# A change to a kernel

A Trainium2 kernel in raw Bass. Each change is traced through the code before it is run; then its result is given, and at the end why.

## The inputs

From the reference program:

~~~python
kernel_name = 'mk_xattn_seq_d2_seqx_r4_f62b4f'
~~~

The reference program's inputs, by name, type and shape:

~~~text
x: float32 [8, 256, 512]
ctx_2048: float32 [8, 256, 512]
mask_1x1xSxS2_fc1: float32 [1, 1, 256, 256]
mask_Bx1xSxS2_ff1: float32 [8, 1, 256, 256]
L0_xattn_ln1_s: float32 [512]
L0_xattn_ln1_b: float32 [512]
L0_xattn_w_qkv: float32 [512, 1536]
L0_xattn_b_qkv: float32 [1536]
L0_xattn_w_ao: float32 [512, 512]
L0_xattn_b_ao: float32 [512]
L0_xattn_ln2_s: float32 [512]
L0_xattn_ln2_b: float32 [512]
L0_xattn_w_q: float32 [512, 512]
L0_xattn_b_q: float32 [512]
L0_xattn_w_kv: float32 [512, 1024]
L0_xattn_b_kv: float32 [1024]
L0_xattn_w_co: float32 [512, 512]
L0_xattn_b_co: float32 [512]
L0_xattn_ln3_s: float32 [512]
L0_xattn_ln3_b: float32 [512]
L0_xattn_w1: float32 [512, 2048]
L0_xattn_b1: float32 [2048]
L0_xattn_w2: float32 [2048, 512]
L0_xattn_b2: float32 [512]
L1_xattn_ln1_w: float32 [512]
L1_xattn_ln1_b: float32 [512]
L1_xattn_ln2_w: float32 [512]
L1_xattn_ln2_b: float32 [512]
L1_xattn_maa_x: float32 [512]
L1_xattn_maa_w1: float32 [512, 160]
L1_xattn_maa_w2: float32 [5, 32, 512]
L1_xattn_maa_stack: float32 [1, 5, 512]
L1_xattn_time_decay: float32 [512]
L1_xattn_td_w1: float32 [512, 64]
L1_xattn_td_w2: float32 [64, 512]
L1_xattn_u: float32 [32, 16, 1]
L1_xattn_Wr: float32 [512, 512]
L1_xattn_Wk: float32 [512, 512]
L1_xattn_Wv: float32 [512, 512]
L1_xattn_Wg: float32 [512, 512]
L1_xattn_Wo: float32 [512, 512]
L1_xattn_gn_w: float32 [512]
L1_xattn_gn_b: float32 [512]
L1_xattn_ffn_maa_k: float32 [512]
L1_xattn_ffn_maa_r: float32 [512]
L1_xattn_Wfk: float32 [512, 512]
L1_xattn_Wfr: float32 [512, 512]
L1_xattn_Wfv: float32 [512, 512]
~~~

## The kernel

This version passes the check below. Parts that the changes do not touch are left out, as marked.

~~~python
from contextlib import ExitStack
import concourse.bass as bass
from concourse import mybir
F32 = mybir.dt.float32
ALU = mybir.AluOpType
ACT = mybir.ActivationFunctionType
AX_X = mybir.AxisListType.X
P = 128
BATCH, SEQ, DM = 8, 256, 512
TT = SEQ // P
CG = DM // P
NH, HD = 16, 32
# ... lines 13 to 21 left out
MIX = 5
MIX_RANK = 32
DECAY_RANK = 64
# ... lines 25 to 28 left out
V_PARTS = 4
V_ROWS = HS // V_PARTS
class Tally:
    def __init__(self, sem, per, unit=1, by=None):
        self.sem, self.per, self.unit, self.by = sem, per, unit, by
# ... lines 34 to 41 left out
def attention_block(nc, sems, T, keep, x2_dram, x3_dram):
    with ExitStack() as ctx:
        def sb(name, *shape):
            return ctx.enter_context(nc.sbuf_tensor("a_" + name, list(shape), F32))
        def sem(name):
            return sems.enter_context(nc.semaphore("a_" + name))
# ... lines 48 to 81 left out
        S = psum("S", HPG, TT * SEQ)
# ... lines 83 to 111 left out
        weights_in = sem("weights_in")
# ... lines 113 to 194 left out
        N_WEIGHT_DMAS, N_BIAS_DMAS = 4, 2
# ... lines 196 to 207 left out
        def _(sp):
# ... lines 209 to 307 left out
            for name, tile in (("w_ao", w_ao), ("w_q", w_q), ("w_kv", w_kv), ("w_co", w_co)):
                sp.dma_start(tile[:, :, :], T[name].rearrange("(c p) n -> p c n", p=P)).then_inc(weights_in, 16)
# ... lines 310 to 392 left out
        def _(pe):
            pe.wait_ge(consts_made, 2)
            class Filler:
# ... lines 396 to 410 left out
                def turn(self, name, k, src):
                    bank, full = self.claim(name, k)
                    for c in range(2):
                        for a in range(TT):
                            col = (2 * (k % 2) + c) * P
                            last = nc.tensor.transpose(bank[:, c * SEQ + a * P:c * SEQ + (a + 1) * P],
                                                       src[:, a * DM + col:a * DM + col + P], ident[:, :])
                    last.then_inc(full, 1)
                def project_T(self, name, k, w, col, actT, reads=None):
                    bank, full = self.claim(name, k, reads)
# ... lines 421 to 425 left out
                    last.then_inc(full, 1)
                def project(self, name, a, w, col, actT, reads=None):
                    bank, full = self.claim(name, a, reads)
# ... lines 429 to 431 left out
                    last.then_inc(full, 1)
# ... lines 433 to 472 left out
                def ff1(self, i):
                    w1 = self.ff_weights(1, i // 2)
                    bank, full = self.claim("f1", i, ("hT3", 1, 0) if i == 0 else None)
                    for m in range(2):
                        col = (2 * (i % 2) + m) * P
# ... lines 478 to 480 left out
                    last.then_inc(full, 1)
                def ff2(self, i):
# ... lines 483 to 486 left out
                    bank, full = self.claim(name, k, ("f1", 2 * quarter + 1, earlier) if a == 0 else None)
# ... lines 488 to 490 left out
                    last.then_inc(full, 1)
            def scores(quad, masked=None):
# ... lines 493 to 498 left out
                for a in range(TT):
                    for j in range(HPG):
                        rows = slice(j * HD, (j + 1) * HD)
                        last = nc.tensor.matmul(S[:, j, a * SEQ:(a + 1) * SEQ], qT[rows, at, g, a * P:(a + 1) * P],
                                                kT[rows, at, g, :], start=True, stop=True)
# ... lines 504 to 531 left out
            def iteration(t):
# ... lines 533 to 589 left out
                if self_ and not cross:
                    pe.wait_ge(weights_in, 16 * N_WEIGHT_DMAS)
# ... lines 592 to 659 left out
        def _(dve):
# ... lines 661 to 668 left out
            def ln_apply(d, st, src):
# ... lines 670 to 672 left out
                for a in range(TT):
                    last = nc.vector.tensor_scalar(h[:, a * DM:(a + 1) * DM], src[:, a * DM:(a + 1) * DM],
                                                   meanvar[:, a, 0:1], rstd[:, a:a + 1], ALU.subtract, ALU.mult)
                last.then_inc(h_made[st].sem, 1)
            def take_q(d, name, at, bias, k):
                dve.wait_ge(*g_filled(d, name, k))
                for m in range(2):
                    last = nc.vector.tensor_scalar(qT[:, at, 2 * k + m, :], g_bank(name, k)[:, m * SEQ:(m + 1) * SEQ],
                                                   vec[:, vi[bias], 2 * k + m:2 * k + m + 1], None, ALU.add)
# ... lines 682 to 686 left out
            def take_self_out(d, k, xc_read):
# ... lines 688 to 692 left out
                nc.vector.tensor_tensor(x[:, k * DM:(k + 1) * DM], g_bank("ao", k)[:, :],
                                        xb[:, k * DM:(k + 1) * DM], ALU.add).then_inc(g_taken["self", "dve"].sem, 1)
                dve.wait_ge(*g_emptied(d, "ao", k))
                ln_half("self", x, k)
            def take_cross_out(d, k):
# ... lines 698 to 701 left out
                nc.vector.tensor_tensor(xo[:, k * DM:(k + 1) * DM], g_bank("co", k)[:, :],
                                        xc[:, k * DM:(k + 1) * DM], ALU.add).then_inc(g_taken["out", "dve"].sem, 1)
            def take_context(quad):
                at, g, d = quad
                dve.wait_ge(o_full[at].sem, o_full[at].at(d, g + 1))
                nc.vector.tensor_scalar(ctxT[:, at, g, :], O[:, 0:SEQ], vec[:, vi["b_v2" if at else "b_v1"], g:g + 1],
                                        None, ALU.add).then_inc(o_taken[at].sem, 1)
            def mask_scores(quad):
                at, g, d = quad
                dve.wait_ge(s_full[at].sem, s_full[at].at(d, g + 1))
                for pair in range(2):
                    last = nc.vector.scalar_tensor_tensor(out=score[:, 2 * pair:2 * pair + 2, :], in0=S[:, 2 * pair:2 * pair + 2, :],
                                                          scalar=-SCORE_SCALE,
                                                          in1=mask[:, at:at + 1, :].to_broadcast([P, 2, TT * SEQ]),
                                                          op0=ALU.mult, op1=ALU.mult)
                last.then_inc(s_taken[at].sem, 1)
            def find_lows(quad):
# ... lines 719 to 721 left out
                for j in range(HPG):
                    for a in range(TT):
                        sc = score[:, j, a * SEQ:(a + 1) * SEQ]
                        last = nc.vector.tensor_tensor_reduce(sc, sc, fill[:, at, a * SEQ:(a + 1) * SEQ], 1.0, 3.0e38,
                                                              ALU.add, ALU.min, low[:, HPG * g + j, a:a + 1])
# ... lines 727 to 733 left out
            def take_ff2(i):
# ... lines 735 to 742 left out
                nc.vector.tensor_tensor(y, g_bank(name, k)[:, :], y, ALU.add)\
                    .then_inc(g_taken[G_TILES[place[name][k]][0], "dve"].sem, 1)
            def fill_mask(at):
                return nc.vector.tensor_scalar(fill[:, at, :], mask[:, at, :], -MASKED, MASKED, ALU.mult, ALU.add)
# ... lines 747 to 880 left out
        def _(act):
# ... lines 882 to 887 left out
            def take_T(d, name, k, dst, scale, bias):
                act.wait_ge(*g_filled(d, name, k))
                bank = g_bank(name, k)
                if scale is None and bias is None:
                    last = nc.scalar.activation(dst[:, 2 * k:2 * k + 2, :].rearrange("p c t -> p (c t)"),
                                                bank[:, :], ACT.Copy)
                else:
                    for m in range(2):
                        c = 2 * k + m
                        last = nc.scalar.activation(dst[:, c, :], bank[:, m * SEQ:(m + 1) * SEQ], ACT.Identity,
# ... lines 898 to 1020 left out
def vectors_b(T):
    for f in range(MIX):
        T[f"stack{f}"] = T["maa_stack"][0, f, :]
    T["u_flat"] = T["u"].rearrange("h s a -> (h s a)")
    T["vecs_b"] = ["m_ln1_w", "m_ln1_b", "m_ln2_w", "m_ln2_b", "maa_x", "time_decay", "u_flat", "gn_w", "gn_b",
                   "ffn_maa_k", "ffn_maa_r", "ln3_s", "ln3_b"] + [f"stack{f}" for f in range(MIX)]
def recurrent_block(nc, sems, T, keep, x2_dram, x3_dram, out_dram):
    with ExitStack() as ctx:
        def sb(name, *shape):
            return ctx.enter_context(nc.sbuf_tensor("b_" + name, list(shape), F32))
        def sem(name):
            return sems.enter_context(nc.semaphore("b_" + name))
# ... lines 1033 to 1040 left out
        W |= {n: shared[i] for n, i in SHARED.items()}
        w_early = keep["w_early"]
        w_ring = [w_early[:, :, i * DM:(i + 1) * DM] for i in range(2)]
# ... lines 1044 to 1052 stand in the diff
                              "u_head", "same_quad", "state_rows", "stateT"))
        x2, xf = (keep[n][:, :].rearrange("p (a n) -> p a n", a=TT) for n in ("x_early", "enc_early"))
        hTf = keep["hT_early"]
        xa = sb("xa", P, TT, DM)
        xaT = sb("xaT", P, CG, SEQ + 1)
# ... lines 1058 to 1065 stand in the diff
        meanvar = sb("meanvar", P, 3, TT, 2)
        std = sb("std", P, 3, TT)
        rstd = sb("rstd", P, 3, TT)
# ... lines 1069 to 1086 left out
        TILES = {
            "a": [("xaT", "act")] * 2 + [("t1", "act")] + [("mix0", "dve"), ("mix1", "dve")] * 2
            + [("k", "act")] * 2 + [("td1", "act")] + [("mix2", "dve"), ("mix3", "dve")] * 2 + [("td2", "act")] * 2
            + [("v", "act")] * 2 + [("r", "act")] * 2 + [("mix4", "dve")] * 2
# ... lines 1091 to 1094 left out
        where, full, taken = {}, {}, {}
        for part_name, tiles in TILES.items():
# ... lines 1097 to 1100 left out
            full[part_name] = Tally(sem(f"{part_name}_full"), sum(t is not None for t in tiles), by="pe")
# ... lines 1102 to 1116 left out
        def tile(name, k):
            if name in place:
                return BANKS["f"][place[name][k] % 2]
            which, n = where[name][k]
            return BANKS[which][n % len(BANKS[which])]
        def upto(which, n, who):
            return sum(t is not None and who in (None, t[1]) for t in TILES[which][:n + 1])
        def filled(b, name, k):
# ... lines 1125 to 1129 left out
            return full[which].sem, full[which].at(b, upto(which, n, None))
# ... lines 1131 to 1145 left out
        def full_sem(name):
            if name in place:
                return f_full[F_TILES[place[name][0]][0]].sem
            return full[where[name][0][0]].sem
        def empty_sem(name):
            if name in place:
                st, _, who = F_TILES[place[name][0]]
                return f_taken[st, who].sem
            which, n = where[name][0]
            return taken[which][TILES[which][n][1]].sem
# ... lines 1156 to 1173 left out
            def f_emptied(self, back, m):
                st, name, _ = F_TILES[m]
                return emptied(self.base - STAGES.index(st) - back, name, place[name].index(m))
# ... lines 1177 to 1183 stand in the diff
        ring_in = [Tally(sem(f"ring_in{i}"), len(FF_STEPS) // 2, 16) for i in range(2)]
        shared_in = {n: Tally(sem("in_" + n), 1, 16) for n in SHARED}
# ... lines 1186 to 1196 left out
        mix_made = Tally(sem("mix_made"), MIX)
# ... lines 1198 to 1237 left out
        def col(name, c):
            return vec[:, vi[name], c:c + 1]
# ... lines 1240 to 1248 left out
        def scan_rows(s):
            return o_dram[s, :, :].rearrange("(h u j) (e t) -> j e h u t", h=N_HEADS, j=JCOLS, e=2)
# ... lines 1251 to 1258 stand in the diff
                rows = v_dram[s, :, :].rearrange("(h q j) t -> h q (j t)", q=V_PARTS, j=V_ROWS)[:, part:part + 1, :]
                sp.dma_start(vs[:, part % 2, :, :].rearrange("p j t -> p (j t)"),
                             rows.to_broadcast([N_HEADS, IQ, V_ROWS * SEQ])).then_inc(vs_in[part].sem, 16)
# ... lines 1262 to 1283 left out
            def body(t):
# ... lines 1285 to 1387 left out
                if a is not None:
                    put(a, "g", 1, g_dram, gT[:, :, :], g_out)
                    put(a, "bonus", 1, bv_dram, mixed[:, 0, :, :], bv_out)
# ... lines 1391 to 1402 left out
                    sp.dma_start(x3_dram[f, :, :].rearrange("(a p) n -> p a n", p=P), xf[:, :, :])\
                        .then_inc(x3_out.sem, 16)
            x2_in.done(sp, 2)
# ... lines 1406 to 1423 stand in the diff
            for tally in (bv_out, g_out, o_out, out_out):
                tally.prime(sp)
            pipeline(sp, body)
# ... lines 1427 to 1433 stand in the diff
                pool.wait_ge(*emptied(a, f"mix{f}", 1))
                alone(pool)
                nc.gpsimd.tensor_tensor(mixed[:, f % 2, :, :], mixed[:, f % 2, :, :], xaT[:, :, 1:SEQ + 1], ALU.add)\
                    .then_inc(mix_made.sem, 1)
            def body(t):
                l, f, a, s, d = t.stages()
                if f is not None:
# ... lines 1441 to 1447 left out
                    nc.gpsimd.tensor_tensor(xf[:, :, :], x2[:, :, :], b2_all[:, :, :].to_broadcast([P, TT, DM]), ALU.add)\
                        .then_inc(xf_made.sem, 1)
                if a is not None:
                    pool.wait_ge(*emptied(a, "xaT", 1))
                    alone(pool)
                    nc.gpsimd.tensor_tensor(sx[:, :, :], xaT[:, :, 0:SEQ], xaT[:, :, 1:SEQ + 1], ALU.subtract)\
# ... lines 1454 to 1458 left out
                if s is not None and s != LAST:
# ... lines 1460 to 1462 left out
                    nc.gpsimd.tensor_tensor(o[:, :, :], o[:, :, :], bv[:, :, :], ALU.add).then_inc(o_made.sem, 1)
                if a is not None and f is not None:
                    add_xa(a, 4)
                if s is not None and s != LAST:
                    pool.wait_ge(rstd_made.sem, rstd_made.at(s, 1))
                    alone(pool)
                    nc.gpsimd.tensor_tensor(o[:, :, :], o[:, :, :], sq[:, :, :], ALU.mult).then_inc(y_made.sem, 1)
# ... lines 1470 to 1475 left out
        def _(pe):
# ... lines 1477 to 1496 left out
            def ff1(t, f, i):
# ... lines 1498 to 1500 left out
                bank = claim(t, "f1", i)
                for m in range(2):
                    col_ = (2 * (i % 2) + m) * P
                    for cg in range(CG):
                        last = nc.tensor.matmul(bank[:, m * SEQ:(m + 1) * SEQ], w1[:, cg, col_:col_ + P], hTf[:, cg, :],
                                                start=(cg == 0), stop=(cg == CG - 1))
                last.then_inc(full_sem("f1"), 1)
            def ff2(t, f, i):
                quarter, at = i // 2, i % 2
                w2 = ff_weights(f, 2, quarter)
                bank = claim(t, "f2", i, place["f1"][2 * quarter + 1] if at == 0 else None)
                for cg in range(CG):
                    last = nc.tensor.matmul(bank[:, :], f1T(quarter, cg)[:, at * P:(at + 1) * P], w2[:, cg, :],
                                            start=(cg == 0), stop=(cg == CG - 1))
                last.then_inc(full_sem("f2"), 1)
            def turn(b, name, src, t=None):
                for k in range(2):
# ... lines 1518 to 1526 left out
                    last.then_inc(full_sem(name), 1)
            def project_T(b, name, w, act, tiles=range(2)):
                for k in tiles:
# ... lines 1530 to 1535 left out
                    last.then_inc(full_sem(name), 1)
            def project(b, name, w, act):
                for a in range(TT):
# ... lines 1539 to 1542 left out
                    last.then_inc(full_sem(name), 1)
            def by_group(b, name, weight_of, act_of):
                for k in range(2):
                    pe.wait_ge(*bank_free(b, name, k))
                    for m in range(2):
                        last = nc.tensor.matmul(tile(name, k)[:, m * SEQ:(m + 1) * SEQ], weight_of(2 * k + m),
                                                act_of(2 * k + m), start=True, stop=True)
                    last.then_inc(full_sem(name), 1)
            def mix_pair(a, fs, k):
                if fs[0] == 0 and k == 0:
                    pe.wait_ge(*emptied(a, "t1", 0))
                for f in fs:
                    pe.wait_ge(*bank_free(a, f"mix{f}", k))
                for m in range(2):
                    c = 2 * k + m
# ... lines 1558 to 1576 stand in the diff
                if u % (STEPS // 2) == 0:
                    pe.wait_ge(osum_made.sem, osum_made.at(s, u // (STEPS // 2)))
                for i in range(IROWS):
                    for j in range(JCOLS):
                        for e in range(2):
                            m = 2 * j + e
                            last = nc.tensor.matmul(bank[m * N_HEADS:(m + 1) * N_HEADS, at:at + SEQ // 2],
# ... lines 1584 to 1587 left out
            def group_norm_last(s):
# ... lines 1589 to 1603 left out
                for a in range(TT):
                    output(sx, a, range(CG), True, False)
                pe.wait_ge(o_in.sem, o_in.at(s, 1))
                for k in range(2):
                    deviation(o, k, False).then_inc(full_sem("dev"), 1)
                pe.wait_ge(*emptied(s, "bonus", 1))
                for k in range(2):
# ... lines 1611 to 1614 left out
                    last.then_inc(full_sem("var"), 1)
                for k in range(2):
                    pe.wait_ge(yg_made.sem, yg_made.at(s, k + 1))
                    for a in range(TT):
                        last = output(o, a, (2 * k, 2 * k + 1), False, True)
                        if k == 1:
                            last.then_inc(full_sem("wo"), 1)
            def first_weights():
                pe.wait_ge(weights_made, 1)
                pe.wait_ge(weights_in, 16 * N_WEIGHT_DMAS)
# ... lines 1625 to 1627 left out
            def body(t):
# ... lines 1629 to 1644 left out
                    pe.wait_ge(xr_made.sem, xr_made.at(d, 2))
                    project(d, "rr", W["Wfr"], g)
                if a is not None:
# ... lines 1648 to 1659 stand in the diff
                    mix_pair(a, (0, 1), 0)
                if d is not None:
                    pe.wait_ge(kk_made.sem, kk_made.at(d, 1))
# ... lines 1663 to 1671 left out
                if a is not None:
                    first_weights()
                    pe.wait_ge(mix_made.sem, mix_made.at(a, 1))
# ... lines 1675 to 1684 stand in the diff
                if s is not None:
                    add_rows(s, 5)
                if f is not None:
# ... lines 1688 to 1692 left out
                if a is not None:
                    pe.wait_ge(*emptied(a, "td1", 0))
                    by_halves(a, "td2", DECAY_RANK, lambda rows, cg: td_w2[rows, cg * P:(cg + 1) * P],
                              lambda rows: tdt[rows, :])
# ... lines 1697 to 1700 left out
                if a is not None:
                    pe.wait_ge(mix_made.sem, mix_made.at(a, 3))
                    project_T(a, "v", loaded("Wv", a), mixed[:, 0, :, :])
# ... lines 1704 to 1706 left out
                    add_rows(s, 7)
                if a is not None:
# ... lines 1709 to 1715 stand in the diff
                    ff1(t, f, 5)
                def gate(tiles):
                    pe.wait_ge(mix_made.sem, mix_made.at(a, 5))
                    project_T(a, "g", loaded("Wg", a), mixed[:, 0, :, :], tiles)
# ... lines 1720 to 1731 left out
                if a is not None:
# ... lines 1733 to 1735 left out
                    by_group(a, "bonus", lambda cg: u_head[:, cg, :], lambda cg: mixed[:, 1, cg, :])
# ... lines 1737 to 1759 left out
            for tally in full.values():
# ... lines 1761 to 1763 left out
        def _(dve):
# ... lines 1765 to 1768 left out
            for cg in range(CG):
                last = nc.vector.tensor_scalar(u_head[:, cg, :], same_head[:, :], col("u_flat", cg), None, ALU.mult)
# ... lines 1771 to 1775 left out
            def step(s, u):
# ... lines 1777 to 1783 left out
                nc.vector.tensor_tensor(slot[:, :, :, 1:SEQ + 1],
                                        ks[:, :, :].unsqueeze(1).to_broadcast([P, JCOLS, IROWS, SEQ]),
                                        vs[:, u // 2 % 2, u % 2 * JCOLS:(u % 2 + 1) * JCOLS, :].unsqueeze(2)
                                        .to_broadcast([P, JCOLS, IROWS, SEQ]), ALU.mult).then_inc(kv_made.sem, 1)
# ... lines 1788 to 1792 left out
                for j in range(JCOLS):
                    x_ = flat(slot[:, j, :, :])
                    last = nc.vector.tensor_tensor_scan(x_, flat(ws[:, :, :]), x_, 0.0, ALU.mult, ALU.add)
# ... lines 1796 to 1800 left out
                nc.vector.tensor_tensor(x_, x_, rs[:, :, :].unsqueeze(1).to_broadcast([P, JCOLS, IROWS, SEQ]),
                                        ALU.mult).then_inc(weighed.sem, 1)
            def shift(a, f, k):
# ... lines 1804 to 1809 stand in the diff
                                                          in0=tile(f"mix{f}", k)[:, m * SEQ:(m + 1) * SEQ],
                                                          scalar=col(f"stack{f}", c), in1=sx[:, c, :],
                                                          op0=ALU.add, op1=ALU.mult)
                last.then_inc(empty_sem(f"mix{f}"), 1)
# ... lines 1814 to 1824 left out
            def ln_apply(b, i, src, dst, links, std_made, h_made):
# ... lines 1826 to 1828 left out
                for a in range(TT):
                    last = nc.vector.tensor_scalar(dst[:, a, :], src[:, a, :], meanvar[:, i, a, 0:1], rstd[:, i, a:a + 1],
                                                   ALU.subtract, ALU.mult)
                last.then_inc(h_made.sem, 1)
            def finish_last(s):
                dve.wait_ge(yn_made.sem, yn_made.at(s, 2))
                for k in range(2):
                    dve.wait_ge(*emptied(s, "dev", k))
                    nc.vector.tensor_tensor(flat(o[:, 2 * k:2 * k + 2, :]), tile("dev", k)[:, :],
                                            flat(g[:, 2 * k:2 * k + 2, :]), ALU.mult).then_inc(y_made.sem, 1)
                for k in range(2):
# ... lines 1840 to 1842 left out
                    nc.vector.tensor_tensor(x_, x_, flat(sq[:, 2 * k:2 * k + 2, :]), ALU.mult).then_inc(yg_made.sem, 1)
                dve.wait_ge(xr_in.sem, xr_in.at(s, 1))
                for k in range(TT):
                    dve.wait_ge(*filled(s, "wo", k))
                    nc.vector.tensor_tensor(xr[:, k, :], tail_tile("wo", k)[:, :], xr[:, k, :], ALU.add)\
                        .then_inc(empty_sem("wo"), 1)
# ... lines 1849 to 1856 left out
                for k in range(2):
                    dve.wait_ge(*emptied(s, "xcT", k))
                    two = slice(2 * k, 2 * k + 2)
# ... lines 1860 to 1862 left out
                    for cg in (2 * k, 2 * k + 1):
                        last = nc.vector.scalar_tensor_tensor(out=bv[:, cg, :], in0=sx2[:, cg, :],
                                                              scalar=col("ffn_maa_k", cg), in1=xcT[:, cg, 1:SEQ + 1],
                                                              op0=ALU.mult, op1=ALU.add)
                last.then_inc(xr_made.sem, 1)
                for cg in range(CG):
                    last = nc.vector.scalar_tensor_tensor(out=g[:, cg, :], in0=sx2[:, cg, :],
                                                          scalar=col("ffn_maa_r", cg), in1=xcT[:, cg, 1:SEQ + 1],
                                                          op0=ALU.mult, op1=ALU.add)
                last.then_inc(xr_made.sem, 1)
            def take_ff2(f, i):
# ... lines 1874 to 1879 left out
                nc.vector.tensor_tensor(xf[:, at, :], tile("f2", i)[:, :], xf[:, at, :], ALU.add)\
                    .then_inc(empty_sem("f2"), 1)
            def body(t):
# ... lines 1883 to 1891 left out
                if a is not None:
                    dve.wait_ge(sx_made.sem, sx_made.at(a, 1))
                    for cg in range(CG):
                        last = nc.vector.scalar_tensor_tensor(out=z[:, cg, :], in0=sx[:, cg, :],
                                                              scalar=col("maa_x", cg), in1=xaT[:, cg, 1:SEQ + 1],
                                                              op0=ALU.mult, op1=ALU.add)
# ... lines 1898 to 1904 left out
                if d is not None:
                    dve.wait_ge(*emptied(d, "rr", 1))
                    for k in range(TT):
                        dve.wait_ge(*filled(d, "kv", k))
                        x_ = flat(o[:, 2 * k:2 * k + 2, :])
                        nc.vector.scalar_tensor_tensor(out=x_, in0=x_, scalar=1.0, in1=tile("kv", k)[:, :],
                                                       op0=ALU.add, op1=ALU.mult).then_inc(empty_sem("kv"), 1)
                        if d == LAST:
                            dve.wait_ge(*emptied(d, "kv", k))
                            nc.vector.scalar_tensor_tensor(out=xr[:, k, :], in0=x_, scalar=0.5, in1=xr[:, k, :],
                                                           op0=ALU.mult, op1=ALU.add).then_inc(out_made.sem, 1)
                if a is not None:
                    shift_pair(a, (0, 1), 1)
                if d is not None and d != LAST:
                    dve.wait_ge(*emptied(d, "kv", 1))
                    x_ = xr[:, :, :].rearrange("p a n -> p (a n)")
                    nc.vector.scalar_tensor_tensor(out=x_, in0=flat(o[:, :, :]), scalar=0.5, in1=x_, op0=ALU.mult,
                                                   op1=ALU.add).then_inc(out_made.sem, 1)
# ... lines 1923 to 1945 left out
                if a is not None:
# ... lines 1947 to 1949 left out
                    nc.vector.tensor_tensor(mixed[:, 1, :, :], kT[:, :, :], rT[:, :, :], ALU.mult).then_inc(rk_made.sem, 1)
                    step(a, 0)
                    for k in range(2):
                        dve.wait_ge(tanh_g.sem, tanh_g.at(a, k + 1))
                        x_ = flat(gT[:, 2 * k:2 * k + 2, :])
                        nc.vector.scalar_tensor_tensor(out=x_, in0=x_, scalar=1.0, in1=tile("g", k)[:, :],
                                                       op0=ALU.add, op1=ALU.mult).then_inc(empty_sem("g"), 1)
                    for k in range(2):
                        dve.wait_ge(*filled(a, "bonus", k))
                        nc.vector.tensor_tensor(flat(mixed[:, 0, 2 * k:2 * k + 2, :]), tile("bonus", k)[:, :],
                                                flat(vT[:, 2 * k:2 * k + 2, :]), ALU.mult)\
                            .then_inc(empty_sem("bonus"), 1)
# ... lines 1962 to 1964 left out
                if s is not None:
# ... lines 1966 to 1968 left out
                    nc.vector.scalar_tensor_tensor(out=flat(o[:, :, :]), in0=flat(o[:, :, :]), scalar=0.5,
                                                   in1=flat(g[:, :, :]), op0=ALU.mult, op1=ALU.mult)\
# ... lines 1971 to 1975 left out
                if s is not None:
                    for k in range(TT):
                        dve.wait_ge(*filled(s, "wo", k))
                        nc.vector.tensor_tensor(xr[:, k, :], tile("wo", k)[:, :], xr[:, k, :], ALU.add)\
                            .then_inc(empty_sem("wo"), 1)
# ... lines 1981 to 1990 left out
                if s is not None:
                    dve.wait_ge(sx2_made.sem, sx2_made.at(s, 1))
                    for dst, name in ((bv, "ffn_maa_k"), (g, "ffn_maa_r")):
                        for cg in range(CG):
                            last = nc.vector.scalar_tensor_tensor(out=dst[:, cg, :], in0=sx2[:, cg, :],
                                                                  scalar=col(name, cg), in1=xcT[:, cg, 1:SEQ + 1],
                                                                  op0=ALU.mult, op1=ALU.add)
# ... lines 1998 to 2005 left out
        def _(act):
# ... lines 2007 to 2014 left out
            def take_ln(b, name, dst, scale, bias, which):
                nc.scalar.copy(dst[:, :, 0:1], stateT[:, :, bass.ds(2 * b + which, 1)])
                for k in range(2):
                    act.wait_ge(*filled(b, name, k))
                    for m in range(2):
                        cg = 2 * k + m
                        last = nc.scalar.activation(dst[:, cg, 1:SEQ + 1], tile(name, k)[:, m * SEQ:(m + 1) * SEQ],
                                                    ACT.Identity, bias=col(bias, cg), scale=col(scale, cg))
                    last.then_inc(empty_sem(name), 1)
            def take(a, name, dst, dram_):
                for k in range(2):
# ... lines 2026 to 2028 left out
                    nc.scalar.activation(flat(dst[:, 2 * k:2 * k + 2, :]), tile(name, k)[:, :], ACT.Copy).then_inc(empty_sem(name), 1)
# ... lines 2030 to 2040 left out
            def take_rows(s, half):
                act.wait_ge(y_summed.sem, y_summed.at(s, (half + 1) * STEPS // 2))
                if half == 0:
                    act.wait_ge(o_out.sem, o_out.at(s, 0))
                nc.scalar.activation(flat(osum[:, STEPS // 2 * half:STEPS // 2 * (half + 1), :]), YS[:, :], ACT.Copy)\
# ... lines 2046 to 2052 left out
            def store_half(s, half, tiles):
                act.wait_ge(osum_made.sem, osum_made.at(s, half + 1))
                alone(act)
                us = slice(STEPS // 2 * half, STEPS // 2 * (half + 1))
# ... lines 2057 to 2059 left out
            def gates_last(s):
# ... lines 2061 to 2063 left out
                for dst, name in ((sx, "gn_b"), (g, "gn_w")):
                    for cg in range(CG):
                        last = nc.scalar.activation(dst[:, cg, :], z[:, cg, :], ACT.Copy, scale=col(name, cg))
                last.then_inc(yn_made.sem, 1)
            def group_norm_last(s):
                nc.scalar.activation(std[:, 0, :], eps_col[:, :].to_broadcast([P, TT]), ACT.Ln)
                for k in range(2):
                    act.wait_ge(*filled(s, "dev", k))
                    nc.scalar.activation(flat(sq[:, 2 * k:2 * k + 2, :]), tile("dev", k)[:, :], ACT.Square)\
                        .then_inc(empty_sem("dev"), 1)
                for k in range(2):
                    act.wait_ge(*filled(s, "var", k))
                    nc.scalar.activation(flat(sq[:, 2 * k:2 * k + 2, :]), tail_tile("var", k)[:, :], ACT.Ln,
                                         bias=eps_col[:, :]).then_inc(empty_sem("var"), 1)
# ... lines 2078 to 2081 left out
            def gelu(f, i):
# ... lines 2083 to 2087 left out
                last.then_inc(empty_sem("f1"), 1)
            def take_hidden(l):
                for k in range(2):
                    act.wait_ge(*filled(l, "hT3", k))
                    for m in range(2):
                        cg = 2 * k + m
                        last = nc.scalar.activation(hTf[:, cg, :], tile("hT3", k)[:, m * SEQ:(m + 1) * SEQ],
                                                    ACT.Identity, bias=col("ln3_b", cg), scale=col("ln3_s", cg))
                    last.then_inc(empty_sem("hT3"), 1)
            def body(t):
# ... lines 2098 to 2104 left out
                if d is not None:
                    for k in range(2):
                        act.wait_ge(*filled(d, "kk", k))
                        nc.scalar.activation(flat(sq[:, 2 * k:2 * k + 2, :]), tile("kk", k)[:, :], ACT.Relu)\
                            .then_inc(empty_sem("kk"), 1)
# ... lines 2110 to 2117 left out
                if d is not None:
                    for k in range(TT):
                        act.wait_ge(*filled(d, "rr", k))
                        nc.scalar.activation(flat(o[:, 2 * k:2 * k + 2, :]), tile("rr", k)[:, :], ACT.Tanh, scale=0.5)\
# ... lines 2122 to 2128 stand in the diff
                    take_rows(s, 0)
                    if s == LAST:
                        store_half(s, 0, range(JMOD))
# ... lines 2132 to 2134 left out
                    begin(s, 6)
                if f is not None and d is not None:
                    gelu(f, 2)
# ... lines 2138 to 2144 stand in the diff
                    begin(s, 7)
                if a is not None:
                    for k in range(2):
# ... lines 2148 to 2156 stand in the diff
                    nc.scalar.activation(wT[:, :, 1:SEQ + 1], wT[:, :, 1:SEQ + 1], ACT.Exp, scale=-1.0)\
                        .then_inc(w_made.sem, 1)
                    act.wait_ge(w_made.sem, w_made.at(a, 1))
                    alone(act)
                    act.dma_start(w_dram[a, :, :].rearrange("(c p) t -> p c t", p=P), wT[:, :, :])\
# ... lines 2162 to 2185 left out
                if s is not None and s != LAST:
# ... lines 2187 to 2190 left out
                    for k in range(2):
                        nc.scalar.activation(flat(o[:, 2 * k:2 * k + 2, :]), tile("dev", k)[:, :], ACT.Copy)\
                            .then_inc(empty_sem("dev"), 1)
                    act.wait_ge(*filled(s, "var", 1))
                    for k in range(2):
                        nc.scalar.activation(flat(sq[:, 2 * k:2 * k + 2, :]), tile("var", k)[:, :], ACT.Ln,
                                             bias=eps_col[:, :]).then_inc(empty_sem("var"), 1)
                    act.wait_ge(*emptied(s, "var", 1))
                    nc.scalar.activation(sq[:, :, :], sq[:, :, :], ACT.Exp, scale=-0.5).then_inc(rstd_made.sem, 1)
                if a is not None:
                    for k in range(2):
# ... lines 2202 to 2204 left out
                        nc.scalar.activation(flat(gT[:, 2 * k:2 * k + 2, :]), tile("g", k)[:, :], ACT.Tanh, scale=0.5)\
                            .then_inc(tanh_g.sem, 1)
                if s is not None and s != LAST:
                    act.wait_ge(y_made.sem, y_made.at(s, 1))
                    for cg in range(CG):
                        last = nc.scalar.activation(o[:, cg, :], o[:, cg, :], ACT.Identity, bias=col("gn_b", cg),
                                                    scale=col("gn_w", cg))
# ... lines 2212 to 2230 left out
    def sb(name, *shape):
        return ctx.enter_context(nc.sbuf_tensor("k_" + name, list(shape), F32))
# ... lines 2233 to 2252 left out
_INPUTS |= {n: "L1_xattn_" + n for n in ("maa_x", "maa_w1", "maa_w2", "maa_stack", "time_decay", "td_w1", "td_w2", "u",
# ... lines 2254 to 2261 left out
    arrays, T = {}, {}
# ... lines 2263 to 2266 left out
        T[name] = nc.dram_tensor(f"in_{name}_dram", a.shape, mybir.dt.from_np(a.dtype), kind="ExternalInput").ap()
# ... lines 2268 to 2273 left out
~~~

## The check

Each version is built for the chip and then run in the instruction-level simulator with its race detector on. The run must end, and the outputs must be finite and agree with the reference within bounds. A version can fail by a data race, a semaphore race, a deadlock, NaN or inf, wrong values, a read of memory that it has not written, or a refusal by the build. The simulator fills memory that was never written with NaN and refuses most reads of bytes that still belong to an earlier tile. The race detector takes semaphore waits and drains, with what follows from them, as order. Queue order serves between TensorE's matmuls and transposes, except in the row-tile case below; on another engine it does not order a compute instruction's write after an earlier compute instruction's read, whatever the distance. It also counts as data races, when nothing orders them, two engines on one PSUM bank and 32-partition quadrant, reads included; two matmuls from different row tiles of one tiling mode into one bank and quadrant; and two Pool instructions in which different Q7 cores both read or both write the same 16 partitions, the cores being counted from each operand's start partition. A wait on an engine's compute instruction covers its earlier compute instructions. Most reads of SBUF or PSUM bytes last written under another tensor's name are refused, padding included.

## Change 1, to the kernel above

~~~diff
--- before.py
+++ after.py
@@ -1044,9 +1044,9 @@
         def f1T(quarter, cg):
             at = 2 * DM + quarter % 2 * SEQ
             return w_early[:, cg, at:at + SEQ]
-        maa_w1 = sb("maa_w1", P, CG, 2 * P)
+        maa_w1 = sb("maa_w1", P, CG, MIX * MIX_RANK)
         maa_w2 = sb("maa_w2", P, 2, DM)
-        td_w1 = sb("td_w1", P, CG, P)
+        td_w1 = sb("td_w1", P, CG, DECAY_RANK)
         td_w2 = sb("td_w2", P, DM)
         vec, b1_col, b2_all, ident, eps_col, same_head, mean_head, dev_head, u_head, same_quad, state_rows, stateT = (
             keep[n] for n in ("vec_b", "b1_col", "b2_all", "ident", "eps_col", "same_head", "mean_head", "dev_head",
@@ -1058,8 +1058,9 @@
         sx = sb("sx", P, CG, SEQ)
         mixed = sb("mixed", P, 2, CG, SEQ)
         z = sb("z", P, CG, SEQ)
-        t1 = sb("t1", P, 2, SEQ)
-        tdt = sb("tdt", P, SEQ)
+        t1 = sb("t1", P, SEQ)
+        t1_last = sb("t1_last", 2 * MIX_RANK, SEQ // 2)
+        tdt = sb("tdt", P, SEQ // 2)
         kT, vT, rT, gT = (sb(n, P, CG, SEQ) for n in ("kT", "vT", "rT", "gT"))
         wT = sb("wT", P, CG, SEQ + 1)
         stats = sb("stats", P, 3, TT, 6)
@@ -1177,7 +1178,6 @@
         STAGES = "lfasd"
         maa_in = sem("maa_in")
         weights_in = sem("weights_in")
-        pads_made = sem("pads_made")
         state_turned = sem("state_turned")
         state_kept = sem("state_kept")
         x2_in = Tally(sem("x2_in"), 1, 16)
@@ -1251,8 +1251,8 @@
         def flat(ap):
             return ap.rearrange("p c t -> p (c t)")
         block = ctx.enter_context(nc.Block())
-        N_MAA_DMAS = 5
-        N_WEIGHT_DMAS = 4 + 2
+        N_MAA_DMAS = 4
+        N_WEIGHT_DMAS = 3 + 2
         @block.sync
         def _(sp):
             def load_part(s, part):
@@ -1406,18 +1406,12 @@
             x3_out.done(sp, 1)
             for tally in ring_in:
                 sp.sem_inc(tally.sem, tally.at(1, 1))
-            sp.wait_ge(pads_made, 1)
-            sp.dma_start(maa_w1[:, :, 0:MIX * MIX_RANK], T["maa_w1"].rearrange("(c p) n -> p c n", p=P))\
-                .then_inc(maa_in, 16)
-            sp.dma_start(maa_w1[:, :, MIX * MIX_RANK:(MIX + 1) * MIX_RANK],
-                         T["maa_w1"].rearrange("(c p) n -> p c n", p=P)[:, :, (MIX - 1) * MIX_RANK:MIX * MIX_RANK])\
-                .then_inc(maa_in, 16)
+            sp.dma_start(maa_w1[:, :, :], T["maa_w1"].rearrange("(c p) n -> p c n", p=P)).then_inc(maa_in, 16)
             sp.dma_start(maa_w2[:, 0, :], T["maa_w2"][0:4, :, :].rearrange("f d n -> (f d) n")).then_inc(maa_in, 16)
             for half in range(2):
                 sp.dma_start(maa_w2[half * MIX_RANK:(half + 1) * MIX_RANK, 1, :], T["maa_w2"][4, :, :]).then_inc(maa_in, 16)
+            sp.dma_start(td_w1[:, :, :], T["td_w1"].rearrange("(c p) n -> p c n", p=P)).then_inc(weights_in, 16)
             for half in range(2):
-                sp.dma_start(td_w1[:, :, half * DECAY_RANK:(half + 1) * DECAY_RANK],
-                             T["td_w1"].rearrange("(c p) n -> p c n", p=P)).then_inc(weights_in, 16)
                 sp.dma_start(td_w2[half * DECAY_RANK:(half + 1) * DECAY_RANK, :], T["td_w2"]).then_inc(weights_in, 16)
             for name in ("Wr", "Wfr"):
                 sp.dma_start(W[name][:, :, :], T[name].rearrange("(c p) n -> p c n", p=P)).then_inc(weights_in, 16)
@@ -1427,7 +1421,6 @@
             sp.wait_ge(out_out.sem, out_out.at(LAST, TT))
         @block.gpsimd
         def _(pool):
-            nc.gpsimd.memset(maa_w1[:, :, :], 0.0).then_inc(pads_made, 1)
             nc.gpsimd.memset(wT[:, :, 0:1], 0.0)
             xf_made.done(pool, 1)
             def add_xa(a, f):
@@ -1558,19 +1551,26 @@
                     for f in fs:
                         rows = slice(f * MIX_RANK, (f + 1) * MIX_RANK)
                         last = nc.tensor.matmul(tile(f"mix{f}", k)[:, m * SEQ:(m + 1) * SEQ],
-                                                maa_w2[rows, 0, c * P:(c + 1) * P], t1[rows, 0, :], start=True, stop=True)
+                                                maa_w2[rows, 0, c * P:(c + 1) * P], t1[rows, :], start=True, stop=True)
                         if m == 1:
                             last.then_inc(full_sem(f"mix{f}"), 1)
             def by_halves(b, name, rank, weight_of, act_of):
                 for k in range(2):
                     pe.wait_ge(*bank_free(b, name, k))
-                for m in range(2):
+                for cg in range(CG):
                     for k in range(2):
                         rows = slice(k * rank, (k + 1) * rank)
-                        last = nc.tensor.matmul(tile(name, k)[:, m * SEQ:(m + 1) * SEQ], weight_of(rows, 2 * k + m),
-                                                act_of(rows), start=True, stop=True)
-                        if m == 1:
+                        last = nc.tensor.matmul(tile(name, k)[:, cg * (SEQ // 2):(cg + 1) * (SEQ // 2)],
+                                                weight_of(rows, cg), act_of(rows), start=True, stop=True)
+                        if cg == CG - 1:
                             last.then_inc(full_sem(name), 1)
+            def narrow(bank, at, rank, weight_of, act):
+                for cg in range(CG):
+                    for half in range(2):
+                        last = nc.tensor.matmul(bank[half * rank:(half + 1) * rank, at:at + SEQ // 2], weight_of(cg),
+                                                act[:, cg, half * (SEQ // 2):(half + 1) * (SEQ // 2)],
+                                                start=(cg == 0), stop=(cg == CG - 1))
+                return last
             def add_rows(s, u):
                 bank, at = YS, SEQ // 2 * (u % (STEPS // 2))
                 pe.wait_ge(weighed.sem, weighed.at(s, u + 1))
@@ -1648,12 +1648,11 @@
                     pe.wait_ge(z_made.sem, z_made.at(a, 1))
                     pe.wait_ge(maa_in, 16 * N_MAA_DMAS)
                     pe.wait_ge(*bank_free(a, "t1", 0))
-                    for m in range(2):
-                        for cg in range(CG):
-                            last = nc.tensor.matmul(tile("t1", 0)[:, m * SEQ:(m + 1) * SEQ],
-                                                    maa_w1[:, cg, m * P:(m + 1) * P], z[:, cg, :],
-                                                    start=(cg == 0), stop=(cg == CG - 1))
-                    last.then_inc(full_sem("t1"), 1)
+                    for cg in range(CG):
+                        nc.tensor.matmul(tile("t1", 0)[:, 0:SEQ], maa_w1[:, cg, 0:P], z[:, cg, :],
+                                         start=(cg == 0), stop=(cg == CG - 1))
+                    narrow(tile("t1", 0), SEQ, MIX_RANK, lambda cg: maa_w1[:, cg, P:P + MIX_RANK], z)\
+                        .then_inc(full_sem("t1"), 1)
                 if s is not None:
                     add_rows(s, 3)
                 if a is not None:
@@ -1675,10 +1674,8 @@
                     project_T(a, "k", loaded("Wk", a), mixed[:, 0, :, :])
                     pe.wait_ge(mix_made.sem, mix_made.at(a, 2))
                     pe.wait_ge(*bank_free(a, "td1", 0))
-                    for cg in range(CG):
-                        last = nc.tensor.matmul(tile("td1", 0)[:, 0:SEQ], td_w1[:, cg, :], mixed[:, 1, cg, :],
-                                                start=(cg == 0), stop=(cg == CG - 1))
-                    last.then_inc(full["a"].sem, 1)
+                    narrow(tile("td1", 0), 0, DECAY_RANK, lambda cg: td_w1[:, cg, :], mixed[:, 1, :, :])\
+                        .then_inc(full["a"].sem, 1)
                     mix_pair(a, (2, 3), 0)
                 if f is not None:
                     ff1(t, f, 3)
@@ -1709,7 +1706,7 @@
                     pe.wait_ge(mix_made.sem, mix_made.at(a, 4))
                     project_T(a, "r", W["Wr"], mixed[:, 1, :, :])
                     by_halves(a, "mix4", MIX_RANK, lambda rows, cg: maa_w2[rows, 1, cg * P:(cg + 1) * P],
-                              lambda rows: t1[rows, 1, :])
+                              lambda rows: t1_last[rows, :])
                 if s is not None and f is None:
                     add_rows(s, 7)
                 if f is not None:
@@ -1804,6 +1801,15 @@
                 dve.wait_ge(*filled(a, f"mix{f}", k))
                 if f == 0 and k == 0:
                     dve.wait_ge(bv_out.sem, bv_out.at(a, 0))
+                if f == 4:
+                    half = slice(k * (SEQ // 2), (k + 1) * (SEQ // 2))
+                    for c in range(CG):
+                        last = nc.vector.scalar_tensor_tensor(out=mixed[:, 0, c, half],
+                                                              in0=tile("mix4", k)[:, c * (SEQ // 2):(c + 1) * (SEQ // 2)],
+                                                              scalar=col("stack4", c), in1=sx[:, c, half],
+                                                              op0=ALU.add, op1=ALU.mult)
+                    last.then_inc(empty_sem("mix4"), 1)
+                    return
                 for m in range(2):
                     c = 2 * k + m
                     last = nc.vector.scalar_tensor_tensor(out=mixed[:, f % 2, c, :],
@@ -2122,7 +2128,8 @@
                             .then_inc(empty_sem("rr"), 1)
                 if a is not None:
                     act.wait_ge(*filled(a, "t1", 0))
-                    nc.scalar.activation(t1[:, :, :], tile("t1", 0)[:, :].rearrange("p (m t) -> p m t", m=2), ACT.Tanh)\
+                    nc.scalar.activation(t1[:, :], tile("t1", 0)[:, 0:SEQ], ACT.Tanh)
+                    nc.scalar.activation(t1_last[:, :], tile("t1", 0)[0:2 * MIX_RANK, SEQ:SEQ + SEQ // 2], ACT.Tanh)\
                         .then_inc(empty_sem("t1"), 1)
                 if s is not None:
                     begin(s, 5)
@@ -2138,7 +2145,7 @@
                 if a is not None:
                     take(a, "k", kT, k_dram)
                     act.wait_ge(*filled(a, "td1", 0))
-                    nc.scalar.activation(tdt[:, :], tile("td1", 0)[:, 0:SEQ], ACT.Tanh).then_inc(empty_sem("td1"), 1)
+                    nc.scalar.activation(tdt[:, :], tile("td1", 0)[:, 0:SEQ // 2], ACT.Tanh).then_inc(empty_sem("td1"), 1)
                 if f is not None:
                     gelu(f, 3)
                 if s is not None:
@@ -2148,9 +2155,10 @@
                         act.wait_ge(*filled(a, "td2", k))
                         if k == 0:
                             act.wait_ge(kwvr_out["w"].sem, kwvr_out["w"].at(a, 0))
-                        for m in range(2):
-                            cg = 2 * k + m
-                            last = nc.scalar.activation(wT[:, cg, 1:SEQ + 1], tile("td2", k)[:, m * SEQ:(m + 1) * SEQ],
+                        at = k * (SEQ // 2)
+                        for cg in range(CG):
+                            last = nc.scalar.activation(wT[:, cg, 1 + at:1 + at + SEQ // 2],
+                                                        tile("td2", k)[:, cg * (SEQ // 2):(cg + 1) * (SEQ // 2)],
                                                         ACT.Exp, bias=col("time_decay", cg))
                         last.then_inc(empty_sem("td2"), 1)
                     act.wait_ge(*emptied(a, "td2", 1))
~~~

### Trace

1. The diff, hunk by hunk.
- `maa_w1` narrows from 256 to 160 columns per `cg`, and `td_w1` from 128 to 64.
- `t1` becomes [128, 256], `t1_last` [64, 128] is new, and `tdt` becomes [128, 128].
- The semaphore `pads_made`, its wait on SP and the Pool memset of `maa_w1` go.
- `N_MAA_DMAS` goes 5 to 4, and `N_WEIGHT_DMAS` 6 to 5. The DMAs are merged.
- PE: `mix_pair` reads `t1[rows, :]`, `by_halves` loops over four `cg` with 128-column pieces, and `narrow` is new. t1 and td1 use `narrow`, and mix4 reads `t1_last`.
- DVE: `shift` gets a branch for f == 4.
- ACT: two Tanh for t1, a narrower Tanh for td1, and Exp of td2 by time half.

2. DMA counts. On `maa_in`: one for `maa_w1`, one for `maa_w2[:, 0, :]`, two for `maa_w2[..., 1, :]`, so 4 × 16 = 64, which is `16 * N_MAA_DMAS`. On `weights_in`: one `td_w1`, two `td_w2`, two for `Wr` and `Wfr`, so 80 = 16 × 5. The old sets gave 5 and 6, so the constants follow exactly. Both waits need the full total, so no partial fill can meet them.

3. Are the narrowed weights fully written? `maa_w1[:, :, :]` takes 5 × 32 = 160 columns in one DMA; the reads are `maa_w1[:, cg, 0:P]` and `P:P + MIX_RANK`, that is 0:128 and 128:160. `td_w1[:, :, :]` takes 64 and is read whole. No zero padding is read any longer, so the memset has no remaining reader.

4. What did the `pads_made` wait order besides the padding? It held SP until Pool's first memset. That memset itself wrote bytes which may have belonged to the attention block. It had no wait before it in its stream, so in the passing kernel the entry of the block must already put the old readers behind. SP now starts at that same entry. The printed lines do not show the end of the attention block, so this rests on `nc.Block()` separating the two. The memset of `wT[:, :, 0:1]` stays. Pool's later `sx` subtraction increments `sx_made` and covers it; DVE waits `sx_made.at(a, 1)`, makes z, PE waits `z_made`, and ACT waits t1's fill long before its `w_dram` DMA. That chain orders the memset before the DMA.

5. The t1 tile in PSUM. Four matmuls write [0:128, 0:256], start at cg 0, stop at cg 3. Then `narrow(..., SEQ, 32, ...)` runs: cg 0 half 0 writes [0:32, 256:384] with start, cg 0 half 1 writes [32:64, 256:384] with start, and so on to cg 3. Does the second start erase the first half's partial sum? The Trainium skill's PSUM page gives the region cleared as the bank times the quadrants written; half 0 is quadrant 0, half 1 quadrant 1. They are disjoint. The clear does touch the finished main group's bits in those quadrants, but only bits are cleared, and nothing adds to it afterwards. The accumulations are right.

6. Does `narrow` put different row tiles in one bank? Both operands span 128 partitions, K = 128, so there is one row position; only the column position moves, 0 and 32. M = 32 equals the output's partition count, with the moving slice `z[:, cg, half*128:...]` of 128 columns. Shapes agree.

7. td1: rank 64, outputs [0:64, 0:128] and [64:128, 0:128], quadrants {0,1} and {2,3}, again disjoint. The weight is [128, 64]. One increment comes after cg 3 half 1, and matmuls complete in program order by the TensorE page, so half 0 is covered. ACT reads `[:, 0:SEQ // 2]` on all 128 partitions, every one written, into `tdt` [128, 128]. Rows 0:64 hold times 0..127 and rows 64:128 hold times 128..255.

8. t1 on ACT. The first Tanh writes `t1[:, :]` from 0:256. The second reads `[0:64, 256:384]` into all of `t1_last` and increments. Could PE read `t1` before the first Tanh has ended? `pe.wait_ge(*emptied(a, "t1", 0))` waits on the second, which covers the earlier ACT instruction. The count for the tile stays one. A next iteration's Tanh waits on a new t1 fill, later on PE than the old mix4 reads, so the overwrite is ordered as well.

9. `by_halves` for td2: k=0 uses rows 0:64, k=1 rows 64:128. The first trip is cg 0: `td_w2[0:64, 0:128]` × `tdt[0:64]` goes to tile 0 columns 0:128, then the k=1 twin goes to tile 1. The middle trip cg 2 fills 256:384; the last, cg 3, fills 384:512 and increments once for each k. Do two row tiles meet in one bank? Each k has its own `tile(name, k)`, which the former loop already required distinct, both tiles being filled together after two `bank_free` waits; nothing here makes k=0 write tile 1. Both halves of `td_w2` hold the same matrix. Values are right: tile k holds all channels for time half k.

10. ACT on td2: k=0 writes `wT[:, cg, 1:129]`, k=1 writes `wT[:, cg, 129:257]`, with bias `col("time_decay", cg)` on the right channel group. Together they cover 1:257, exactly the range the second Exp takes after `emptied(a, "td2", 1)`. The `kwvr_out["w"]` wait precedes the first write at k == 0. The name `at` becomes local to ACT's body; whether left-out lines use it is unseen.

11. mix4. `by_halves` with rank 32 reads `maa_w2[0:32, 1]` with `t1_last[0:32]`, then rows 32:64 with 32:64. Both `maa_w2` halves carry `T["maa_w2"][4]`, and start partitions match. Row tiles 0 and 32 go to separate tiles again.

12. `shift` with f == 4, k=0 now writes `mixed[:, 0, c, 0:128]` for all four c, where it used to write only c = 0, 1. Who still reads `mixed[:, 0, 2:4]`? PE's `project_T(a, "v", ...)`, which PE issues before mix4; `filled(a, "mix4", 0)` comes from a later matmul and covers it. k=1 fills 128:256. Input is `tile("mix4", k)[:, c*128:(c+1)*128]`, matching step 9's layout, with `sx[:, c, half]` and `col("stack4", c)`. Pool's `add_xa` waits for `emptied(a, "mix4", 1)`, the second increment on DVE, covering both halves before it adds. The early `return` skips only the ordinary loop.

13. DVE operands: one PSUM input, one SBUF input, all from partition 0; legal. SBUF use shrinks: `t1` plus `t1_last` is 1536 bytes against 2048, and the rest is smaller also.

14. Weighing. No fault follows from the printed lines. The riskiest access is `narrow`'s interleaved accumulation, closed by `bank[half * rank:(half + 1) * rank, ...]` falling on whole quadrants. Next is the loss of the SP wait, where the attention block's end is unseen. The forecast is that the version passes.

Verdict before the run: it passes the check (chance of passing: 90 in 100).

### Result

The version passed the check. It also gave the right result on a Trainium2 chip.

## Why change 1 passed

A near version failed with a data race:

~~~text
PsumBankConflict: PSUM bank conflict (core 0): PE WRITE(b_a_bank2) and the earlier PE WRITE(b_a_bank2) both use PSUM bank 4, partitions 0-31, and nothing orders them: the earlier instruction is PE instruction #3225 and engine PE is only synchronized with PE instructions through #3219. PSUM collision: two Tensor Engine matmuls from different row tiles (stationary operands at SBUF partitions 0 and 64, tiling mode 64x128) write the same PSUM bank quadrant (partitions 0-127 and 0-127) without ordering. The PE array runs different row tiles of one tiling mode concurrently; on trn2 this is NRT error 1004 (PSUM_COLLISION) at 4 or more fp32 columns per matmul and silently wrong sums at 1-2 columns.
[cut]
~~~

From that version to this one:

~~~diff
--- before.py
+++ after.py
@@ -1558,14 +1558,11 @@
                 for k in range(2):
                     pe.wait_ge(*bank_free(b, name, k))
-                for m in range(2):
-                    for n in range(2):
-                        for k in range(2):
-                            half = (n + k) % 2
-                            rows = slice(half * rank, (half + 1) * rank)
-                            at = m * SEQ + half * (SEQ // 2)
-                            last = nc.tensor.matmul(tile(name, k)[:, at:at + SEQ // 2], weight_of(rows, 2 * k + m),
-                                                    act_of(rows), start=True, stop=True)
-                            if m == 1 and n == 1:
-                                last.then_inc(full_sem(name), 1)
+                for cg in range(CG):
+                    for k in range(2):
+                        rows = slice(k * rank, (k + 1) * rank)
+                        last = nc.tensor.matmul(tile(name, k)[:, cg * (SEQ // 2):(cg + 1) * (SEQ // 2)],
+                                                weight_of(rows, cg), act_of(rows), start=True, stop=True)
+                        if cg == CG - 1:
+                            last.then_inc(full_sem(name), 1)
             def narrow(bank, at, rank, weight_of, act):
                 for cg in range(CG):
@@ -1805,4 +1802,13 @@
                 if f == 0 and k == 0:
                     dve.wait_ge(bv_out.sem, bv_out.at(a, 0))
+                if f == 4:
+                    half = slice(k * (SEQ // 2), (k + 1) * (SEQ // 2))
+                    for c in range(CG):
+                        last = nc.vector.scalar_tensor_tensor(out=mixed[:, 0, c, half],
+                                                              in0=tile("mix4", k)[:, c * (SEQ // 2):(c + 1) * (SEQ // 2)],
+                                                              scalar=col("stack4", c), in1=sx[:, c, half],
+                                                              op0=ALU.add, op1=ALU.mult)
+                    last.then_inc(empty_sem("mix4"), 1)
+                    return
                 for m in range(2):
                     c = 2 * k + m
@@ -2150,7 +2156,8 @@
                         if k == 0:
                             act.wait_ge(kwvr_out["w"].sem, kwvr_out["w"].at(a, 0))
-                        for m in range(2):
-                            cg = 2 * k + m
-                            last = nc.scalar.activation(wT[:, cg, 1:SEQ + 1], tile("td2", k)[:, m * SEQ:(m + 1) * SEQ],
+                        at = k * (SEQ // 2)
+                        for cg in range(CG):
+                            last = nc.scalar.activation(wT[:, cg, 1 + at:1 + at + SEQ // 2],
+                                                        tile("td2", k)[:, cg * (SEQ // 2):(cg + 1) * (SEQ // 2)],
                                                         ACT.Exp, bias=col("time_decay", cg))
                         last.then_inc(empty_sem("td2"), 1)
~~~

The easiest place to break was `by_halves`. Splitting time over partitions gives stationary operands at two row positions: `rows = slice(k * rank, (k + 1) * rank)`, for td2 at 0 and 64.

The PSUM page says that different row tiles may not access one PSUM bank at the same time, and that software must order them. TensorE queue order is not enough there.

The passing loop ties the row tile to the bank through the same `k`. All four writes to `tile(name, 0)` use the first row tile and all four to `tile(name, 1)` the second. The time half then fills a bank across four `cg`, so `shift` and the td2 Exp had to read it that way.

The near version set `half = (n + k) % 2`. For `k` = 0 the `n` = 0 matmul used rows 0:64 and the `n` = 1 matmul rows 64:128, both into `tile(name, 0)`, at different columns, with no wait between. The message names this rule: partitions 0 and 64, mode 64x128, one bank and quadrant. Its rows of 64 point to td2 as the likely pair; the printed part names no source line. mix4 ran the same loop with rank 32, so the same fault is likely there (not run to a message).

`narrow` avoids it: its operands span 128 partitions, so there is one row tile, and its halves write different output quadrants.

The trace in hindsight. The forecast was right. Step 9 decided it: it asks whether two row tiles meet in a bank and finds one row tile per `tile(name, k)`. Steps 10 and 12 rightly check that the readers follow the new layout. Step 14 ranks `narrow` as riskiest; the near run points to `by_halves`.

Recounted: 4 × 16 = 64, 5 × 16 = 80, and 1536 against 2048 bytes hold.

Step 4 leaned on the unseen end of the attention block; the pass settles that removing the SP wait raised no detected race. Step 9 leaned on the left-out `BANKS` for the two tiles being distinct, and step 10 left open the name `at`; the pass settles both for the simulator.

To carry over. When a change places matmul operands at several partition ranges, list for every PSUM bank which stationary start partitions write it; two row tiles of one tiling mode in one bank and quadrant need real ordering, even at disjoint columns and even though both are TensorE instructions.
